# A change to a kernel

A Trainium2 kernel in raw Bass. Each change is traced through the code before it is run; then its result is given, and at the end why.

## The inputs

From the reference program:

~~~python
kernel_name = 'mk_cond_resid_d1_seqx_r4_1c5ae6'
~~~

The reference program's inputs, by name, type and shape:

~~~text
x: float32 [128, 64, 256]
cond_1024: float32 [128, 256]
L0_cond_w_q: float32 [256, 256]
L0_cond_b_q: float32 [256]
L0_cond_w_k: float32 [256, 256]
L0_cond_b_k: float32 [256]
L0_cond_w_v: float32 [256, 256]
L0_cond_b_v: float32 [256]
L0_cond_w_o: float32 [256, 256]
L0_cond_b_o: float32 [256]
L0_cond_w_f1: float32 [256, 1024]
L0_cond_b_f1: float32 [1024]
L0_cond_w_f2: float32 [1024, 256]
L0_cond_b_f2: float32 [256]
L0_cond_w_ada: float32 [256, 1536]
L0_cond_b_ada: float32 [1536]
~~~

## The kernel

This version passes the check below. Parts that the changes do not touch are left out, as marked.

~~~python
import math
from contextlib import ExitStack
import numpy as np
import concourse.bass as bass
from concourse import mybir
F32 = mybir.dt.float32
BF16 = mybir.dt.bfloat16
F16 = mybir.dt.float16
ALU = mybir.AluOpType
ACT = mybir.ActivationFunctionType
AX = mybir.AxisListType
P = 128
EPS = 1e-7
EPS2 = 1e-14
LN_TINY = 1e-18
LN_EPS = 1e-6
MAX_ARG = float(np.float32(1.0 - 1e-5))
AM = 0.5 * math.log((1 + MAX_ARG) / (1 - MAX_ARG))
QK_UP = 64.0
SERIES_BELOW = 0.25
def _beta(a, b):
    return math.exp(math.lgamma(a) + math.lgamma(b) - math.lgamma(a + b))
def after(eng, sem, count):
    if isinstance(count, int) and count <= 0:
        return
    eng.wait_ge(sem, count)
def build(nc, x, cond, w_q, b_q, w_k, b_k, w_v, b_v, w_o, b_o, w_f1, b_f1, w_f2, b_f2, w_ada, b_ada, out):
    B, S, D = x.shape
    FF = w_f1.shape[1]
    H = 16
    HD = D // H
    C = D // P
    FC = FF // P
    TB = P // S
    T = B // TB
    HALF = T // 2
    RATIO = _beta(HD / 2, 0.5) / _beta(D / 2, 0.5)
    G = H // 2
    VW = HD + 1
    NF = 3 * H + 3
    SCALE = 1.0 / math.sqrt(HD)
    assert TB == 2 and C == 2 and H == 16 and HD == 16
    with ExitStack() as ctx:
        def sb(name, shape, dt=F32):
            return ctx.enter_context(nc.sbuf_tensor(name, shape, dt))
        def ps(name, shape):
            return ctx.enter_context(nc.psum_tensor(name, shape, F32))
        def sem(name):
            return ctx.enter_context(nc.semaphore(name))
        mod_dram = nc.dram_tensor("mod_rows", (B, 3 * D), F32).ap()
        mod2_dram = nc.dram_tensor("mod2_rows", (T // 2, TB, 2, 2 * D), F32).ap()
        gate2_dram = nc.dram_tensor("gate2_rows", (T // 2, TB, 2, D), F32).ap()
        x_all = sb("x_all", [P, T, D])
        g_all = sb("g_all", [P, T, D])
        flat = g_all[:, :, :].rearrange("p t d -> p (t d)")
        at = [0]
        def scratch(n):
            at[0] += n
            return flat[:, at[0] - n:at[0]]
# ... lines 60 to 73 left out
        OUT_COLS = slice(P, P + D)
        NORM_COLS = slice(0, 4, 3)
# ... lines 76 to 106 left out
        qkT = sb("qkT", [P, 2, G, P], F16)
# ... lines 108 to 128 left out
        xa = sb("xa", [P, 2, D])
        gates2 = (gate[:, :, :], bqkv[:, 0:2 * D].rearrange("p (j d) -> p j d", j=2))
        mod_b = sb("mod_b", [P, 2, 2 * D])
        mods2 = (mod[:, :, :], mod_b[:, :, :])
        qk4s = (qk4[:, :, :, :, :], mod_b[:, :, :].rearrange("p j n -> p (j n)").bitcast(F16).rearrange(
            "p (a h r d) -> p a h r d", a=2, h=H, r=4))
        lnx2 = (lnx, t)
        t2 = qkT[:, :, :, :].rearrange("p a g n -> p (a g n)").bitcast(F32).rearrange(
            "p (k j d) -> p k j d", k=2, j=2)
        t2T = qk4[:, :, :, :, :].rearrange("p a h r d -> p (a h r d)").bitcast(F32).rearrange(
            "p (k j c n) -> p k j c n", k=2, j=2, c=C)
        t2s = pT[:, :, :, :].rearrange("p e g n -> p (e g n)").rearrange("p (k j d) -> p k j d", k=2, j=2)
        bias_left = xa[:, :, :].rearrange("p j d -> p (j d)")
# ... lines 142 to 161 left out
        p_qkv = ps("p_qkv", [P, 1024])
        p_s = ps("p_s", [P, 1024])
        s_bank = [p_s[:, 0:512], p_s[:, 512:1024], p_o[:, 0:512], p_o[:, 512:1024]]
        cond_in = sem("cond_in"); wada_in = sem("wada_in"); bada_in = sem("bada_in")
        w1_in = sem("w1_in"); w2_in = sem("w2_in"); b1_in = sem("b1_in")
# ... lines 167 to 180 left out
        rt_ready = sem("rt_ready"); ln_rows = sem("ln_rows"); ct_ready = sem("ct_ready")
        tT_psum = sem("tT_psum"); tT_ready = sem("tT_ready")
        qkv_psum = sem("qkv_psum"); u_ready = sem("u_ready"); u_squared = sem("u_squared")
        heads_summed = sem("heads_summed"); rows_summed = sem("rows_summed"); roots_ready = sem("roots_ready"); rlim_ready = sem("rlim_ready")
        ln_taken = sem("ln_taken"); y0_ready = sem("y0_ready"); newton = sem("newton"); fac_ready = sem("fac_ready");
        qk_ready = sem("qk_ready"); high_ready = sem("high_ready"); low_ready = sem("low_ready"); again_ready = sem("again_ready"); v_ready = sem("v_ready")
        rows_begun = sem("rows_begun"); qkT_in = sem("qkT_in")
        s_psum = sem("s_psum"); p_ready = sem("p_ready")
        attend_begun = sem("attend_begun"); o_psum = sem("o_psum"); rden_ready = sem("rden_ready"); o_ready = sem("o_ready")
        oT_psum = sem("oT_psum"); oT_ready = sem("oT_ready")
        z_psum = sem("z_psum"); z_ready = sem("z_ready"); zg_ready = sem("zg_ready")
        xg_summed = sem("xg_summed"); z_squared = sem("z_squared"); zg_squared = sem("zg_squared")
        stats_kept = sem("stats_kept")
# ... lines 194 to 210 left out
        def row(k):
            if k >= 26:
                return bn[:, :, :].rearrange("p t k -> p (t k)")[:, (k - 26) * T:(k - 25) * T]
            return arrays[:, k, :]
        x_t = x.rearrange("(t b) s d -> (b s) t d", b=TB)
        out_t = out.rearrange("(t b) s d -> (b s) t d", b=TB)
        def bcast(vec, n):
            return vec.rearrange("(a n) -> a n", a=1).broadcast_to([P, n])
        def mod_row(i, b, lo, hi):
            return mod_dram[bass.ds(TB * i + b, 1), lo:hi].broadcast_to([S, hi - lo])
        def pair_row(dram, i, b):
            row_ = dram[bass.ds(i, 1), b, :, :].rearrange("a j n -> a (j n)")
            return row_.broadcast_to([S, row_.shape[-1]])
        L_A, L_B, L_C, L_D, L_E, L_H, L_L, L_G = 0, 1, 2, 3, 4, 5, 6, 7
        FIRST = 8
        M_A, M_Q, M_B, M_N, M_P, M_D, M_O = 0, 1, 2, 6, 7, 8, 9
        TURN = 8
        GROUP = 4
        TAIL = 3
        FIN_STEPS = 15
        def run_slots(eng, slot, first, items, slots):
            for s in range(first):
                slot(s // 2, s % 2)
            with eng.Fori(first // 2, items // 2) as h:
                slot(h, 0)
                slot(h, 1)
            for s in range(items, slots):
                slot(s // 2, s % 2)
        def count(n):
            return min(n, T) if isinstance(n, int) else n
        def run_tiles(eng, slot):
            run_slots(eng, slot, FIRST, T, T + L_G)
        def run_pairs(eng, slot):
            for s in range(HALF + M_O):
                slot(s // TURN, s % TURN)
        def on(h, off, lag, items=T):
            return not isinstance(h, int) or 0 <= 2 * h + off - lag < items
        def at_start(h, off):
            return isinstance(h, int) and h == 0 and off == 0
        def on2(h, off, lag):
            return not isinstance(h, int) or 0 <= TURN * h + off - lag < HALF
        def on_sum(h, off, lag):
            return not isinstance(h, int) or 0 <= TURN * h + off - lag < HALF - TAIL
        def group_at(h, off, lag):
            if (off - lag) % GROUP or not on2(h, off, lag):
                return None
            return (TURN // GROUP) * h + (off - lag) // GROUP
        def parity(off, lag):
            return ((off - lag) % TURN) // GROUP
        block = ctx.enter_context(nc.Block())
        @block.sync
        def _(sp):
# ... lines 263 to 276 left out
            def slot(h, off):
                if on(h, off, L_A):
                    i, k = 2 * h + off, off % 2
                    after(sp, t_ready, i - 1)
                    for b in range(TB):
                        sp.dma_start(mod[S * b:S * b + S, k, :], mod_row(i, b, 0, 2 * D)).then_inc(mod_in[k], 16)
                if on(h, off, L_H):
                    i, k = 2 * h + off - L_H, (off - L_H) % 2
                    sp.wait_ge(again_ready, 2 * i + 2)
                    after(sp, s_psum, i)
                    sp.sem_inc(rows_begun, 1)
                    sp.dma_start(qkT[:, :, :, :].rearrange("p a g n -> p (a g) n"),
                                 qk4s[k].rearrange("p a h r d -> p (a h r d)"), transpose=True).then_inc(qkT_in, 16)
                if on(h, off, L_L):
                    i, k = 2 * h + off - L_L, (off - L_L) % 2
                    after(sp, zg_ready, i - 1)
                    for b in range(TB):
                        sp.dma_start(gate[S * b:S * b + S, k, :], mod_row(i, b, 2 * D, 3 * D)).then_inc(gate_in[k], 16)
            run_tiles(sp, slot)
# ... lines 296 to 323 left out
        def _(pool):
# ... lines 325 to 341 left out
            def token_root(i, k):
                pool.wait_ge(t_squared, i + 1)
                after(pool, ct_ready, i - 1)
                pool.tensor_tensor(rt[:, k:k + 1], ss_t[:, k:k + 1], c_mhalf[:, 0:1], ALU.pow).then_inc(rt_ready, 1)
            def head_roots(i):
                pool.wait_ge(y0_ready, i + 1)
                pool.wait_ge(rows_summed, i + 1)
                after(pool, roots_ready, i)
                pool.tensor_tensor(nw[:, 0, :], y0[:, :], y0[:, :], ALU.mult).then_inc(newton, 1)
                pool.wait_ge(newton, 4 * i + 1)
                pool.tensor_tensor(nw[:, 1, :], nw[:, 0, :], hs[:, :], ALU.mult).then_inc(newton, 1)
                pool.wait_ge(newton, 4 * i + 2)
                pool.tensor_tensor(nw[:, 2, :], nw[:, 1, :], c_three[:, :], ALU.subtract).then_inc(newton, 1)
                pool.wait_ge(newton, 4 * i + 3)
                pool.tensor_tensor(nw[:, 3, :], nw[:, 2, :], y0[:, :], ALU.mult).then_inc(newton, 1)
                pool.wait_ge(newton, 4 * i + 4)
                after(pool, fac_ready, i)
                pool.tensor_tensor(roots[:, :], nw[:, 3, :], c_fac[:, :], ALU.mult).then_inc(roots_ready, 1)
            def scale_v(i, k):
                pool.wait_ge(fac_ready, i + 1)
                pool.wait_ge(ones_set, 1)
                after(pool, o_psum, i - 1)
                pool.tensor_tensor(v[:, k, :, 0:HD], u[:, k, 2 * D:3 * D].rearrange("p (h d) -> p h d", d=HD),
                                   fac[:, 2 * H:3 * H].unsqueeze(2).broadcast_to([P, H, HD]), ALU.mult).then_inc(v_ready, 1)
            def low_parts(i, k):
                pool.wait_ge(high_ready, i + 1)
                pool.wait_ge(qk_ready, 2 * i + 2)
                after(pool, qkT_in, 16 * (i - 1))
                big = qk4s[k]
                low = bass.AP(big.tensor, big.offset + 2 * HD, [[8 * H * HD, P], [4 * H * HD - HD, 2], [4 * HD, H], [1, HD]])
                pool.tensor_tensor(low, qk[:, :].rearrange("p (a h d) -> p a h d", a=2, d=HD), big[:, :, :, 0, :],
                                   ALU.subtract).then_inc(low_ready, 1)
            def keep_stats(i, k):
                pool.wait_ge(z_squared, i + 1)
                pool.wait_ge(zg_squared, i + 1)
                pool.wait_ge(xg_summed, i + 1)
                pool.tensor_copy(stats[:, bass.ds(i, 1), :].rearrange("p a n -> p (a n)"), st[:, k, :]).then_inc(stats_kept, 1)
            def slot(h, off):
                if on(h, off, L_C):
                    token_root(2 * h + off - L_C, (off - L_C) % 2)
                if on(h, off, L_E):
                    low_parts(2 * h + off - L_E, (off - L_E) % 2)
                    scale_v(2 * h + off - L_E, (off - L_E) % 2)
                if on(h, off, L_D):
                    head_roots(2 * h + off - L_D)
                if on(h, off, L_G):
                    keep_stats(2 * h + off - L_G, (off - L_G) % 2)
            run_tiles(pool, slot)
            def token_roots2(i):
                pool.wait_ge(t2_squared, 2 * i + 2)
                after(pool, ct2_ready, i)
                pool.tensor_tensor(rt2[:, :], ss2[:, :], c_mhalf[:, 0:2], ALU.pow).then_inc(rt2_ready, 1)
            def inner_roots(i):
                pool.wait_ge(hh_ready, i + 1)
                after(pool, ch_ready, i)
                pool.tensor_tensor(rh[:, :], hh[:, :], c_mhalf[:, 0:2], ALU.pow).then_inc(rh_ready, 1)
            def output_roots(g, q):
                pool.wait_ge(ff_squared, 2 * GROUP * g + 2 * GROUP)
                after(pool, fin_step, FIN_STEPS * (g - 1) + 1)
                pool.tensor_tensor(rf[:, :], fst[:, q, 0, :], c_mhalf[:, :], ALU.pow).then_inc(rf_ready, 1)
            def norm_roots(g):
                pool.wait_ge(fin_step, FIN_STEPS * g + 4)
                pool.tensor_tensor(ina[:, :], fin[:, 3, :], c_mhalf[:, :], ALU.pow).then_inc(ina_ready, 1)
            def slot2(h, off):
                slots = TURN * h + off
                if on2(h, off, M_B):
                    inner_roots(slots - M_B)
                if group_at(h, off, M_N) is not None:
                    output_roots(group_at(h, off, M_N), parity(off, M_N))
                if on2(h, off, M_A):
                    token_roots2(slots - M_A)
                if group_at(h, off, M_N) is not None:
                    norm_roots(group_at(h, off, M_N))
# ... lines 415 to 433 left out
        def _(act):
# ... lines 435 to 450 left out
            def rsq():
                asked[0] += 1
                act.wait_ge(vec_asks, asked[0])
                act.activation(row(W1_), row(W0), ACT.Ln).then_inc(ln_rows, 1)
                rsqs[0] += 1
                act.wait_ge(ln_rows, rsqs[0])
                act.activation(row(W2_), row(W1_), ACT.Exp, scale=-0.5).then_inc(act_answers, 1)
            def elementwise(f, src, dst):
                asked[0] += 1
                act.wait_ge(vec_asks, asked[0])
                act.activation(row(dst), row(src), f).then_inc(act_answers, 1)
# ... lines 462 to 469 left out
            for m in range(C):
                act.activation(wff[:, m, OUT_COLS], p_s[:, m * 512:m * 512 + D], ACT.Copy).then_inc(ffw_made, 1)
                act.activation(wff[:, m, 3 * P * m:3 * P * m + P], s_bank[2 + m][:, m * P:m * P + P], ACT.Copy).then_inc(ffw_made, 1)
            act.activation(wff[:, 0, 3 * P:4 * P], s_bank[2][:, P:2 * P], ACT.Copy, scale=2.0).then_inc(ffw_made, 1)
            act.activation(bias_left[0:3, OUT_COLS], p_oz[0:3, 0:D], ACT.Copy).then_inc(ffw_made, 1)
            act.activation(bias_left[0:3, :].rearrange("p (b n) -> p b n", n=P)[:, NORM_COLS, :],
                           p_oz[0:3, D:2 * D].rearrange("p (b n) -> p b n", n=P), ACT.Copy, scale=2.0).then_inc(ffw_made, 1)
            def high_parts(i, k):
                act.wait_ge(qk_ready, 2 * i + 2)
                after(act, qkT_in, 16 * (i - 1))
                act.activation(qk4s[k][:, :, :, 0, :], qk[:, :].rearrange("p (a h d) -> p a h d", a=2, d=HD), ACT.Copy).then_inc(high_ready, 1)
            def evac_oT(i):
                act.wait_ge(oT_psum, i + 1)
                after(act, z_psum, i)
                act.activation(oT[:, :, :, :].rearrange("p e b s -> p b e s"), p_oz[:, 0:D].rearrange("p (b e s) -> p b e s", b=TB, e=2),
                               ACT.Copy).then_inc(oT_ready, 1)
            def evac_tT(i, k):
                act.wait_ge(tT_psum, i + 1)
                after(act, qkv_psum, i - 1)
                act.activation(tT[:, k, :, :].rearrange("p c n -> p (c n)"), p_t[:, 0:D], ACT.Copy).then_inc(tT_ready, 1)
            def square_u(i, k):
                act.wait_ge(u_ready, i + 1)
                after(act, heads_summed, i)
                act.activation(usq[:, :], u[:, k, :], ACT.Square).then_inc(u_squared, 1)
            def square_t(i, k):
                act.wait_ge(t_ready, i + 1)
                after(act, rt_ready, i - 1)
                after(act, t_squared, i)
                act.activation(junk[:, 0, :], t[:, :], ACT.Square, accum_out=ss_t[:, k:k + 1]).then_inc(t_squared, 1)
            def inverse_norms(i):
                act.wait_ge(rows_summed, i + 1)
                after(act, y0_ready, i)
                act.activation(lnh[:, :], hs[:, :], ACT.Ln, bias=c_tiny[:, 0:1]).then_inc(ln_taken, 1)
                act.wait_ge(ln_taken, i + 1)
                after(act, roots_ready, i)
                act.activation(y0[:, :], lnh[:, :], ACT.Exp, scale=-0.5).then_inc(y0_ready, 1)
            def square_z(i, k):
                act.wait_ge(z_ready, i + 1)
                after(act, stats_kept, i - 1)
                after(act, z_squared, i)
                act.activation(junk[:, 1, :], z[:, :], ACT.Square, accum_out=st[:, k, 0:1]).then_inc(z_squared, 1)
            def square_zg(i, k):
                act.wait_ge(zg_ready, i + 1)
                after(act, zg_squared, i)
                act.activation(junk[:, 2, :], g_all[:, bass.ds(i, 1), :].rearrange("p a d -> p (a d)"),
                               ACT.Square, accum_out=st[:, k, 3:4]).then_inc(zg_squared, 1)
            def exp_scores(i):
                act.wait_ge(s_psum, i + 1)
                after(act, o_psum, i)
                act.activation(pT[:, :, :, :].rearrange("p e g n -> p (e g n)"), p_s[:, :],
                               ACT.Exp, scale=SCALE / (QK_UP * QK_UP)).then_inc(p_ready, 1)
            def slot(h, off):
                if on(h, off, L_D):
                    square_u(2 * h + off - L_D, (off - L_D) % 2)
                if on(h, off, L_B):
                    evac_tT(2 * h + off - L_B, (off - L_B) % 2)
                if on(h, off, L_G):
                    square_z(2 * h + off - L_G, (off - L_G) % 2)
                if on(h, off, L_E):
                    high_parts(2 * h + off - L_E, (off - L_E) % 2)
                if on(h, off, L_A):
                    square_t(2 * h + off - L_A, (off - L_A) % 2)
                if on(h, off, L_D):
                    inverse_norms(2 * h + off - L_D)
                if on(h, off, L_L):
                    evac_oT(2 * h + off - L_L)
                if on(h, off, L_H):
                    exp_scores(2 * h + off - L_H)
                if on(h, off, L_G):
                    square_zg(2 * h + off - L_G, (off - L_G) % 2)
            run_tiles(act, slot)
            def scale_x(i, j):
                n = 2 * i + j
                after(act, x1_ready, n - 1)
                act.activation(xa[:, j, :], x_all[:, bass.ds(n, 1), :].rearrange("p a d -> p (a d)"), ACT.Copy,
                               scale=arrays[:, ALPHA, bass.ds(n, 1)]).then_inc(xa_ready, 1)
# ... lines 546 to 555 left out
            def square_t2(i, j, k):
                n = 2 * i + j
                act.wait_ge(t2_ready, n + 1)
                after(act, rt2_ready, i)
                after(act, t2_squared, n - 1)
                act.activation(junk2[:, 0, j, :], t2[:, k, j, :], ACT.Square, accum_out=ss2[:, j:j + 1]).then_inc(t2_squared, 1)
            def clip_rows(i, j, k):
                act.wait_ge(ct2_ready, i + 1)
                after(act, qf_ready, 2 * (i - 1))
                after(act, t2T_psum, i - 1)
                act.activation(t2s[:, k, j, :], t2[:, k, j, :], ACT.Copy, scale=ct2[:, k, j:j + 1]).then_inc(t2s_ready, 1)
            def evac_t2T(i, k):
                act.wait_ge(t2T_psum, i + 1)
                after(act, ff_psum, 2 * (i - 1))
                act.activation(t2T[:, k, :, :, :].rearrange("p j c n -> p (j c n)"), p_t[:, :], ACT.Copy).then_inc(t2T_ready, 1)
            def square_ff(i, j, q, col):
                n = 2 * i + j
                act.wait_ge(ff_ready, n + 1)
                after(act, ff_squared, n - 1)
                act.activation(junk2[:, 1, j, :], ff[:, j, :], ACT.Square, accum_out=fst[:, q, 0, col + j:col + j + 1]).then_inc(ff_squared, 1)
            def square_fg(i, j, r, q, col):
                n = 2 * i + j
                act.wait_ge(fg_ready, n + 1)
                after(act, fg_squared, n - 1)
                act.activation(junk2[:, 2, j, :], fgs[r][:, j, :], ACT.Square, accum_out=fst[:, q, 1, col + j:col + j + 1]).then_inc(fg_squared, 1)
            def tanh_norm(g):
                act.wait_ge(fin_step, FIN_STEPS * g + 5)
                act.activation(th[:, :], fin[:, 4, :], ACT.Tanh).then_inc(th_ready, 1)
            def diagonals(i, k, q, col, g):
                act.wait_ge(al2_ready, g + 1)
                act.wait_ge(be2_ready, g + 1)
                after(act, out_psum, i - 1)
                for j in range(2):
                    for n, fac2 in enumerate((al2, be2)):
                        act.activation(diags[k][j][n], ident[:, :], ACT.Copy, scale=fac2[:, q, col + j:col + j + 1]).then_inc(diag_ready, 1)
            def evac_out(i, k):
                act.wait_ge(out_psum, i + 1)
                act.activation(x_all[:, bass.ds(2 * i, 2), :].rearrange("p a d -> p (a d)"), s_bank[2 + k][:, :], ACT.Copy).then_inc(out_ready, 1)
# ... lines 594 to 623 left out
        def _(pe):
# ... lines 625 to 631 left out
            for k in range(FC // 2):
                after(pe, w1T_made, k - 1)
                for m in range(4):
                    fc, c = 2 * k + m // 2, m % 2
                    mm = pe.transpose(s_bank[2 + k % 2][:, m * P:m * P + P], w1[:, c, fc * P:fc * P + P], ident[:, :])
                mm.then_inc(w1T_psum, 1)
            pe.wait_ge(wada_in, 16)
            pe.wait_ge(scale_plus, 2)
# ... lines 640 to 642 left out
            for n, bank in enumerate((p_qkv[:, 0:512], p_qkv[:, 512:1024], p_oz[:, :])):
                for c in range(C):
                    pe.matmul(bank, condT[:, c, :], wada[:, c, n * 512:n * 512 + 512], start=c == 0, stop=False)
                mm = pe.matmul(bank, one_row, bada[:, n * 512:n * 512 + 512], start=False, stop=True)
            mm.then_inc(ada_psum, 1)
            pe.wait_ge(w1T_made, FC // 2)
            pe.wait_ge(w2_in, 16)
            pe.wait_ge(b1rep_made, 2)
            pe.wait_ge(ada_made, 2)
            def inner_sum(dst, lhs, rhs):
                for fc in range(FC):
                    mm = pe.matmul(dst, lhs(fc), rhs(fc), start=fc == 0, stop=fc == FC - 1)
                return mm
# ... lines 656 to 665 left out
            def transpose_t(i):
                pe.wait_ge(t_ready, i + 1)
                after(pe, tT_ready, i)
                for c in range(C):
                    mm = pe.transpose(p_t[:, c * P:c * P + P], t[:, c * P:c * P + P], ident[:, :])
                mm.then_inc(tT_psum, 1)
            def output_waits(i):
                pe.wait_ge(o_ready, i + 1)
                after(pe, z_ready, i)
            def transpose_o(i):
                for b in range(TB):
                    mm = pe.transpose(p_oz[:, b * P:b * P + P], o[:, b, :, :].rearrange("p g d -> p (g d)"), ident[:, :])
                mm.then_inc(oT_psum, 1)
            def project_o(i):
                pe.wait_ge(oT_ready, i + 1)
                for c in range(C):
                    mm = pe.matmul(p_oz[:, 0:D], oT[:, c, :, :].rearrange("p b s -> p (b s)"), wo[:, c, :], start=c == 0, stop=c == C - 1)
                mm.then_inc(z_psum, 1)
            def scores_wait(i):
                pe.wait_ge(qkT_in, 16 * i + 16)
                after(pe, p_ready, i)
            def scores(i):
                for g in range(G):
                    for e in range(2):
                        rows = slice(64 * e, 64 * e + 64)
                        for b in range(TB):
                            tok = slice(S * b, S * b + S)
                            col = 512 * e + S * g
                            mm = pe.matmul(p_s[tok, col:col + S], qkT[rows, 1, g, tok], qkT[rows, 0, g, tok], start=True, stop=True,
                                           skip_group_check=True)
                mm.then_inc(s_psum, 1)
            def qkv(i, k, a):
                if a == 0:
                    pe.wait_ge(tT_ready, i + 1)
                    after(pe, u_ready, i)
                for c in range(C):
                    mm = pe.matmul(p_qkv[:, a * D:a * D + D], tT[:, k, c, :], wqkv[:, c, a * D:a * D + D], start=c == 0, stop=c == C - 1)
                return mm
            def attend(i, k):
                pe.wait_ge(p_ready, i + 1)
# ... lines 706 to 708 left out
                for g in range(G):
                    for b in range(TB):
                        keys = slice(S * b, S * b + S)
                        for e in range(2):
                            col = 512 * b + g * VW
                            mm = pe.matmul(p_o[S * e:S * e + S, col:col + VW], pT[keys, e, g, :], v[keys, k, 2 * g + e, :],
                                           start=True, stop=True, skip_group_check=True)
                mm.then_inc(o_psum, 1)
            def slot(h, off):
                if isinstance(h, int) and 2 * h + off == 2:
                    pe.wait_ge(ffw_made, 8)
                if on(h, off, L_B):
# ... lines 721 to 726 left out
                    attend(2 * h + off - L_L, (off - L_L) % 2)
                if on(h, off, L_C):
                    qkv(i, k, 2).then_inc(qkv_psum, 1)
                if on(h, off, L_L):
                    output_waits(2 * h + off - L_L)
                if on(h, off, L_H):
                    scores_wait(2 * h + off - L_H)
                if on(h, off, L_L):
                    transpose_o(2 * h + off - L_L)
                if on(h, off, L_H):
                    scores(2 * h + off - L_H)
                if on(h, off, L_L):
                    project_o(2 * h + off - L_L)
            run_tiles(pe, slot)
            def transpose_t2(i, k):
                pe.wait_ge(t2s_ready, 2 * i + 2)
                after(pe, t2T_ready, i)
                for m in range(4):
                    mm = pe.transpose(p_t[:, m * P:m * P + P], t2s[:, k, m // 2, (m % 2) * P:(m % 2) * P + P], ident[:, :])
                mm.then_inc(t2T_psum, 1)
            def inner_start(i, k):
                after(pe, qf_ready, 2 * (i - 1))
                after(pe, ff_ready, 2 * (i - 1))
                for j in range(2):
                    pe.matmul((p_qkv, p_s)[k][:, 512 * j:512 * j + 512], ones16[:, :], ff_bias[:, :], start=True, stop=False)
            def inner(i, j, k):
                pe.wait_ge(t2T_ready, i + 1)
                for c in range(C):
                    mm = pe.matmul((p_qkv, p_s)[k][:, 512 * j + c * P:512 * j + 512], t2T[:, k, j, c, :], wff[:, c, c * P:2 * D],
                                   start=False, stop=c == C - 1)
                mm.then_inc(ff_psum, 1)
            def add_up(i, k, r):
                pe.wait_ge(diag_ready, 4 * i + 4)
                pe.wait_ge(fg_ready, 2 * i + 2)
                after(pe, out_ready, i - 1)
                for j in range(2):
                    acc = s_bank[2 + k][:, j * D:j * D + D]
                    xt, x1 = (big[:, bass.ds(2 * i + j, 1), :].rearrange("p a d -> p (a d)") for big in (x_all, g_all))
                    pe.matmul(acc, ident[:, :], xt, start=True, stop=False)
                    pe.matmul(acc, diags[k][j][0], x1, start=False, stop=False)
                    mm = pe.matmul(acc, diags[k][j][1], fgs[r][:, j, :], start=False, stop=True)
                mm.then_inc(out_psum, 1)
            def slot2(h, off):
                slots = TURN * h + off
                if on_sum(h, off, M_O):
                    add_up(slots - M_O, (off - M_O) % 2, (off - M_O) % TURN)
                if on2(h, off, M_Q):
                    i, k = slots - M_Q, (off - M_Q) % 2
                    transpose_t2(i, k)
                    inner_start(i, k)
                    for j in range(2):
                        inner(i, j, k)
# ... lines 779 to 782 left out
        def _(dve):
# ... lines 784 to 800 left out
            def step(ins):
                ins.then_inc(vec_step, 1)
                steps[0] += 1
                dve.wait_ge(vec_step, steps[0])
            def tt(dst, a, b, f):
                step(dve.tensor_tensor(row(dst), row(a), row(b), f))
            def ts(dst, a, s1, f1_, s2=None, f2_=None):
                if f2_ is None:
                    step(dve.tensor_scalar(row(dst), row(a), s1, None, f1_))
                else:
                    step(dve.tensor_scalar(row(dst), row(a), s1, s2, f1_, f2_))
            def stt(dst, a, s1, b, f1_, f2_):
                step(dve.scalar_tensor_tensor(out=row(dst), in0=row(a), scalar=s1, in1=row(b), op0=f1_, op1=f2_))
            def ask():
                dve.drain().then_inc(vec_asks, 1)
                asks[0] += 1
            def take():
                dve.wait_ge(act_answers, asks[0])
            def take_rsq(dst):
                take()
                tt(W3, W2_, W2_, ALU.mult)
                stt(W3, W3, -0.5, W0, ALU.mult, ALU.mult)
                stt(dst, W3, 1.5, W2_, ALU.add, ALU.mult)
            def log_map_argument():
                take_rsq(W4)
                tt(W5, W0, W4, ALU.mult)
                ts(W5, W5, MAX_ARG, ALU.min)
                ts(W6, W5, -1.0, ALU.mult, 1.0, ALU.add)
                step(dve.reciprocal(row(W6), row(W6)))
                stt(W7, W5, 1.0, W6, ALU.add, ALU.mult)
                ask()
            def log_map_series():
                tt(W9, W5, W5, ALU.mult)
                ts(W10, W9, 1.0 / 15, ALU.mult)
                for m in (13, 11, 9, 7, 5, 3):
                    stt(W10, W10, 1.0 / m, W9, ALU.add, ALU.mult)
                stt(W10, W10, 1.0, W5, ALU.add, ALU.mult)
                tt(W10, W10, W4, ALU.mult)
            def log_map_norm(var):
                take()
                stt(W8, W8, 0.5, W4, ALU.mult, ALU.mult)
                tt(W10, W10, W8, ALU.subtract)
                stt(W10, W5, SERIES_BELOW, W10, ALU.is_lt, ALU.mult)
                tt(W12, W8, W10, ALU.add)
                tt(W0, W12, W12, ALU.mult)
                stt(W0, var, 0.0, W0, ALU.max, ALU.mult)
                ts(W0, W0, LN_EPS, ALU.add)
                ask()
            def scale_of_norm(dst):
                take_rsq(W4)
                tt(dst, W12, W4, ALU.mult)
            def tile_of(big, i):
                return big[:, bass.ds(i, 1), :].rearrange("p a d -> p (a d)")
            def modulate(i, k, half):
                dve.wait_ge(mod_in[k], 32 * half + 32)
                after(dve, t_ready, i)
                dve.scalar_tensor_tensor(out=lnx[:, :], in0=tile_of(x_all, i), scalar=arrays[:, MEAN, bass.ds(i, 1)],
                                         in1=mod[:, k, D:2 * D], op0=ALU.subtract, op1=ALU.mult).then_inc(ln_half, 1)
# ... lines 859 to 898 left out
            def shift_t(i, k):
                dve.wait_ge(ln_half, i + 1)
                after(dve, tT_psum, i)
                after(dve, t_squared, i)
                dve.scalar_tensor_tensor(out=t[:, :], in0=lnx[:, :], scalar=arrays[:, R1, bass.ds(i, 1)],
                                         in1=mod[:, k, 0:D], op0=ALU.mult, op1=ALU.add).then_inc(t_ready, 1)
            def clip_t(i, k):
                dve.wait_ge(rt_ready, i + 1)
                after(dve, u_ready, i - 1)
                dve.tensor_scalar(ct[:, k:k + 1], rt[:, k:k + 1], AM, 1.0, ALU.mult, ALU.min).then_inc(ct_ready, 1)
            def project(i, k):
                dve.wait_ge(qkv_psum, i + 1)
                dve.wait_ge(ct_ready, i + 1)
                after(dve, qk_ready, 2 * i - 2)
                after(dve, v_ready, i - 1)
                after(dve, u_squared, i - 1)
                dve.scalar_tensor_tensor(out=u[:, k, :], in0=p_qkv[:, 0:3 * D], scalar=ct[:, k:k + 1],
                                         in1=bqkv[:, :], op0=ALU.mult, op1=ALU.add).then_inc(u_ready, 1)
            def sum_squares(i):
                dve.wait_ge(u_squared, i + 1)
                after(dve, roots_ready, i)
                dve.tensor_reduce(hs[:, 0:3 * H], usq[:, :].rearrange("p (a d) -> p a d", d=HD), AX.X, ALU.add).then_inc(heads_summed, 1)
            def sum_rows(i):
                dve.wait_ge(heads_summed, i + 1)
                dve.tensor_reduce(hs[:, 3 * H:NF], hs[:, 0:3 * H].rearrange("p (a h) -> p a h", h=H), AX.X, ALU.add).then_inc(rows_summed, 1)
            def softmax_sums(i):
                dve.wait_ge(o_psum, i + 1)
                after(dve, o_ready, i)
                dve.reciprocal(rden[:, :, :], p_oh[:, :, :, HD]).then_inc(rden_ready, 1)
            def normalise(i):
                dve.wait_ge(rden_ready, i + 1)
                after(dve, oT_psum, i)
                dve.tensor_tensor(o[:, :, :, :], p_oh[:, :, :, 0:HD],
                                  rden[:, :, :].unsqueeze(3).broadcast_to([P, TB, G, HD]), ALU.mult).then_inc(o_ready, 1)
            def add_bo(i):
                dve.wait_ge(z_psum, i + 1)
                after(dve, z_squared, i)
                after(dve, zg_ready, i)
                dve.tensor_tensor(z[:, :], p_oz[:, 0:D], bo[:, :], ALU.add).then_inc(z_ready, 1)
            def gate_z(i, k, half):
                dve.wait_ge(z_ready, i + 1)
                dve.wait_ge(gate_in[k], 32 * half + 32)
                after(dve, stats_kept, i - 1)
                dve.scalar_tensor_tensor(out=tile_of(g_all, i), in0=z[:, :], scalar=1.0, in1=gate[:, k, :],
                                         op0=ALU.mult, op1=ALU.mult, accum_out=st[:, k, 1:2]).then_inc(zg_ready, 1)
            def dot_x(i, k):
                dve.wait_ge(zg_ready, i + 1)
                after(dve, xg_summed, i)
                dve.scalar_tensor_tensor(out=junk[:, 3, :], in0=tile_of(x_all, i), scalar=1.0, in1=tile_of(g_all, i),
                                         op0=ALU.mult, op1=ALU.mult, accum_out=st[:, k, 2:3]).then_inc(xg_summed, 1)
            def limit(i):
                dve.wait_ge(roots_ready, i + 1)
                after(dve, fac_ready, i)
                dve.tensor_tensor(rlim[:, :], roots[:, 3 * H:NF], c_lim[:, :], ALU.min).then_inc(rlim_ready, 1)
            def factors(i):
                dve.wait_ge(rlim_ready, i + 1)
                after(dve, qk_ready, 2 * i)
                after(dve, v_ready, i)
                dve.tensor_tensor(fac[:, :].rearrange("p (a h) -> p a h", a=3),
                                  roots[:, 0:3 * H].rearrange("p (a h) -> p a h", a=3),
                                  rlim[:, :].unsqueeze(2).broadcast_to([P, 3, H]), ALU.min).then_inc(fac_ready, 1)
            def scale_qk(i, k):
                dve.wait_ge(fac_ready, i + 1)
                after(dve, low_ready, i)
                for a in range(2):
                    part = slice(a * D, a * D + D)
                    dve.tensor_tensor(qk[:, part].rearrange("p (h d) -> p h d", d=HD), u[:, k, part].rearrange("p (h d) -> p h d", d=HD),
                                      fac[:, a * H:a * H + H].unsqueeze(2).broadcast_to([P, H, HD]), ALU.mult).then_inc(qk_ready, 1)
            def repeat_parts(i, k):
                dve.wait_ge(high_ready, i + 1)
                dve.wait_ge(low_ready, i + 1)
                after(dve, qkT_in, 16 * (i - 1))
                q4, k4 = (qk4s[k][:, a, :, :, :].rearrange("p h (y z) d -> p h y z d", y=2) for a in range(2))
                dve.tensor_copy(q4[:, :, :, 1, :], q4[:, :, :, 0, :]).then_inc(again_ready, 1)
                dve.tensor_copy(k4[:, :, 1, :, :], k4[:, :, 0, :, :]).then_inc(again_ready, 1)
            def slot(h, off):
                if on(h, off, L_E):
                    limit(2 * h + off - L_E)
                if on(h, off, L_A) and not at_start(h, off):
                    modulate(2 * h + off - L_A, (off - L_A) % 2, h + (off - L_A) // 2)
                if on(h, off, L_E):
                    factors(2 * h + off - L_E)
                    scale_qk(2 * h + off - L_E, (off - L_E) % 2)
                if on(h, off, L_A):
                    shift_t(2 * h + off - L_A, (off - L_A) % 2)
# ... lines 984 to 987 left out
                    softmax_sums(2 * h + off - L_L)
                if on(h, off, L_C):
                    clip_t(2 * h + off - L_C, (off - L_C) % 2)
                if on(h, off, L_L):
                    normalise(2 * h + off - L_L)
                if on(h, off, L_E):
                    repeat_parts(2 * h + off - L_E, (off - L_E) % 2)
                if on(h, off, L_C):
                    project(2 * h + off - L_C, (off - L_C) % 2)
                if on(h, off, L_G):
                    gate_z(2 * h + off - L_G, (off - L_G) % 2, h + (off - L_G) // 2)
                    dot_x(2 * h + off - L_G, (off - L_G) % 2)
                if isinstance(h, int) and 2 * h + off == T + L_L - 1:
                    split_ff_bias()
                if on(h, off, L_L):
# ... lines 1003 to 1005 left out
            def first_sum(i, j):
                n = 2 * i + j
                dve.wait_ge(xa_ready, n + 1)
                g = tile_of(g_all, n)
                dve.scalar_tensor_tensor(out=g, in0=g, scalar=arrays[:, BETA, bass.ds(n, 1)], in1=xa[:, j, :],
                                         op0=ALU.mult, op1=ALU.add).then_inc(x1_ready, 1)
            def scale_t2(i, j, k, half):
                n = 2 * i + j
                dve.wait_ge(mod2_in[k], 32 * half + 32)
                dve.wait_ge(x1_ready, n + 1)
                after(dve, t2_ready, n - 1)
                dve.scalar_tensor_tensor(out=lnx2[j][:, :], in0=tile_of(g_all, n), scalar=arrays[:, MEAN1, bass.ds(n, 1)],
                                         in1=mods2[k][:, j, D:2 * D], op0=ALU.subtract, op1=ALU.mult).then_inc(ln2_half, 1)
            dve.wait_ge(stats_kept, T)
# ... lines 1020 to 1074 left out
            def shift_t2(i, j, k):
                n = 2 * i + j
                dve.wait_ge(ln2_half, n + 1)
                after(dve, t2s_ready, n - 3)
                after(dve, t2_squared, n - 3)
                dve.scalar_tensor_tensor(out=t2[:, k, j, :], in0=lnx2[j][:, :], scalar=arrays[:, R2, bass.ds(n, 1)],
                                         in1=mods2[k][:, j, 0:D], op0=ALU.mult, op1=ALU.add).then_inc(t2_ready, 1)
            def clip_t2(i, k):
                dve.wait_ge(rt2_ready, i + 1)
                after(dve, t2s_ready, 2 * (i - 1))
                dve.tensor_scalar(ct2[:, k, :], rt2[:, :], AM, 1.0, ALU.mult, ALU.min).then_inc(ct2_ready, 1)
            def inner_square(i, j, k):
                n = 2 * i + j
                dve.wait_ge(ff_psum, n + 1)
                after(dve, qf_ready, n - 1)
                after(dve, hh_ready, i)
                dve.scalar_tensor_tensor(out=junk2[:, 3, j, :].rearrange("p (b n) -> p b n", n=P), in0=(p_qkv, p_s)[k][:, 512 * j:512 * j + 512].rearrange("p (b n) -> p b n", n=P)[:, NORM_COLS, :],
                                         scalar=1.0, in1=t2s[:, k, j, :].rearrange("p (b n) -> p b n", n=P), op0=ALU.mult, op1=ALU.mult,
                                         accum_out=qf[:, j:j + 1]).then_inc(qf_ready, 1)
            def inner_norm(i):
                dve.wait_ge(qf_ready, 2 * i + 2)
                after(dve, rh_ready, i)
                dve.tensor_scalar(hh[:, :], qf[:, :], bb[:, 0:1], 0.0, ALU.add, ALU.max).then_inc(hh_ready, 1)
            def inner_factors(i):
                dve.wait_ge(rh_ready, i + 1)
                after(dve, ff_ready, 2 * i)
                dve.tensor_scalar(ch[:, :], rh[:, :], AM, 1.0, ALU.mult, ALU.min).then_inc(ch_ready, 1)
            def mlp_output(i, j, k):
                n = 2 * i + j
                dve.wait_ge(ch_ready, i + 1)
                after(dve, ff_squared, n - 1)
                after(dve, fg_ready, n - 1)
                dve.scalar_tensor_tensor(out=ff[:, j, :], in0=(p_qkv, p_s)[k][:, 512 * j + P:512 * j + P + D], scalar=ch[:, j:j + 1],
                                         in1=b2[:, :], op0=ALU.mult, op1=ALU.add).then_inc(ff_ready, 1)
            def gate_mlp(i, j, k, r, half):
                n = 2 * i + j
                dve.wait_ge(ff_ready, n + 1)
                dve.wait_ge(gate2_in[k], 32 * half + 32)
                after(dve, out_psum, i - (TURN - 1))
                dve.tensor_tensor(fgs[r][:, j, :], ff[:, j, :], gates2[k][:, j, :], ALU.mult).then_inc(fg_ready, 1)
            def dot_x1(i, j, r, q, col):
                n = 2 * i + j
                dve.wait_ge(fg_ready, n + 1)
                after(dve, xf_summed, n - 1)
                dve.scalar_tensor_tensor(out=junk[:, j, :], in0=tile_of(g_all, n), scalar=1.0, in1=fgs[r][:, j, :],
                                         op0=ALU.mult, op1=ALU.mult, accum_out=fst[:, q, 2, col + j:col + j + 1]).then_inc(xf_summed, 1)
            def fin_op(g, k, ins):
                ins.then_inc(fin_step, 1)
                dve.wait_ge(fin_step, FIN_STEPS * g + (k + 1))
            def output_norms(g, q):
                dve.wait_ge(rf_ready, g + 1)
                dve.wait_ge(fg_squared, 2 * GROUP * g + 2 * GROUP)
                after(dve, th_ready, g)
                after(dve, ina_ready, g)
                cf, f = fin[:, 0, :], lambda k: fin[:, k, :]
                fin_op(g, 0, dve.tensor_scalar(cf, rf[:, :], AM, 1.0, ALU.mult, ALU.min))
                fin_op(g, 1, dve.tensor_tensor(f(1), cf, cf, ALU.mult))
                fin_op(g, 2, dve.tensor_tensor(f(2), f(1), fst[:, q, 1, :], ALU.mult))
                fin_op(g, 3, dve.tensor_scalar(f(3), f(2), EPS2, None, ALU.add))
            def output_root(g):
                dve.wait_ge(ina_ready, g + 1)
                fin_op(g, 4, dve.tensor_tensor(fin[:, 4, :], fin[:, 3, :], ina[:, :], ALU.mult))
# ... lines 1137 to 1157 left out
            def tail_sums(i):
                dve.wait_ge(al2_ready, HALF // GROUP)
                dve.wait_ge(be2_ready, HALF // GROUP)
                q, r, col = (i // GROUP) % 2, i % TURN, 2 * (i % GROUP)
                for j in range(2):
                    n, half_sum = 2 * i + j, 2 * (i - (HALF - TAIL)) + j
                    dve.scalar_tensor_tensor(out=tile_of(g_all, n), in0=tile_of(g_all, n), scalar=al2[:, q, col + j:col + j + 1],
                                             in1=tile_of(x_all, n), op0=ALU.mult, op1=ALU.add).then_inc(tail_half, 1)
                    dve.wait_ge(tail_half, half_sum + 1)
                    dve.scalar_tensor_tensor(out=tile_of(x_all, n), in0=fgs[r][:, j, :], scalar=be2[:, q, col + j:col + j + 1],
                                             in1=tile_of(g_all, n), op0=ALU.mult, op1=ALU.add).then_inc(tail_ready, 1)
            def slot2(h, off):
                slots = TURN * h + off
# ... lines 1171 to 1208 left out
_WEIGHTS = ["w_q", "b_q", "w_k", "b_k", "w_v", "b_v", "w_o", "b_o", "w_f1", "b_f1", "w_f2", "b_f2", "w_ada", "b_ada"]
_INS = ["x", "cond_1024"] + ["L0_cond_" + n for n in _WEIGHTS]
def kernel(**inputs):
# ... lines 1212 to 1215 left out
    for name in _INS:
        a = np.ascontiguousarray(inputs[name])
        arrays[f"in_{name}"] = a
        args.append(nc.dram_tensor(f"in_{name}", a.shape, mybir.dt.from_np(a.dtype), kind="ExternalInput").ap())
    out = nc.dram_tensor("out", inputs["x"].shape, F32, kind="ExternalOutput").ap()
# ... lines 1221 to 1224 left out
~~~

## The check

Each version is built for the chip and then run in the instruction-level simulator with its race detector on. The run must end, and the outputs must be finite and agree with the reference within bounds. A version can fail by a data race, a semaphore race, a deadlock, NaN or inf, wrong values, a read of memory that it has not written, or a refusal by the build. The simulator fills memory that was never written with NaN and refuses most reads of bytes that still belong to an earlier tile. The race detector takes semaphore waits and drains, with what follows from them, as order. Queue order serves between TensorE's matmuls and transposes, except in the row-tile case below; on another engine it does not order a compute instruction's write after an earlier compute instruction's read, whatever the distance. It also counts as data races, when nothing orders them, two engines on one PSUM bank and 32-partition quadrant, reads included; two matmuls from different row tiles of one tiling mode into one bank and quadrant; and two Pool instructions in which different Q7 cores both read or both write the same 16 partitions, the cores being counted from each operand's start partition. A wait on an engine's compute instruction covers its earlier compute instructions. Most reads of SBUF or PSUM bytes last written under another tensor's name are refused, padding included.

## Change 1, to the kernel above

~~~diff
--- before.py
+++ after.py
@@ -132,6 +132,8 @@
         mods2 = (mod[:, :, :], mod_b[:, :, :])
         qk4s = (qk4[:, :, :, :, :], mod_b[:, :, :].rearrange("p j n -> p (j n)").bitcast(F16).rearrange(
             "p (a h r d) -> p a h r d", a=2, h=H, r=4))
+        qkTs = (qkT[:, :, :, :], g_all[:, T - 4:T, :].rearrange("p t d -> p (t d)").bitcast(F16).rearrange(
+            "p (a g n) -> p a g n", a=2, g=G))
         lnx2 = (lnx, t)
         t2 = qkT[:, :, :, :].rearrange("p a g n -> p (a g n)").bitcast(F32).rearrange(
             "p (k j d) -> p k j d", k=2, j=2)
@@ -247,6 +249,8 @@
             return not isinstance(h, int) or 0 <= 2 * h + off - lag < items
         def at_start(h, off):
             return isinstance(h, int) and h == 0 and off == 0
+        def last_tile(h, off, lag):
+            return isinstance(h, int) and 2 * h + off - lag == T - 1
         def on2(h, off, lag):
             return not isinstance(h, int) or 0 <= TURN * h + off - lag < HALF
         def on_sum(h, off, lag):
@@ -283,9 +287,10 @@
                 if on(h, off, L_H):
                     i, k = 2 * h + off - L_H, (off - L_H) % 2
                     sp.wait_ge(again_ready, 2 * i + 2)
-                    after(sp, s_psum, i)
+                    if last_tile(h, off, L_H):
+                        sp.wait_ge(s_psum, i)
                     sp.sem_inc(rows_begun, 1)
-                    sp.dma_start(qkT[:, :, :, :].rearrange("p a g n -> p (a g) n"),
+                    sp.dma_start(qkTs[0 if last_tile(h, off, L_H) else k].rearrange("p a g n -> p (a g) n"),
                                  qk4s[k].rearrange("p a h r d -> p (a h r d)"), transpose=True).then_inc(qkT_in, 16)
                 if on(h, off, L_L):
                     i, k = 2 * h + off - L_L, (off - L_L) % 2
@@ -684,14 +689,14 @@
             def scores_wait(i):
                 pe.wait_ge(qkT_in, 16 * i + 16)
                 after(pe, p_ready, i)
-            def scores(i):
+            def scores(i, rows_of):
                 for g in range(G):
                     for e in range(2):
                         rows = slice(64 * e, 64 * e + 64)
                         for b in range(TB):
                             tok = slice(S * b, S * b + S)
                             col = 512 * e + S * g
-                            mm = pe.matmul(p_s[tok, col:col + S], qkT[rows, 1, g, tok], qkT[rows, 0, g, tok], start=True, stop=True,
+                            mm = pe.matmul(p_s[tok, col:col + S], rows_of[rows, 1, g, tok], rows_of[rows, 0, g, tok], start=True, stop=True,
                                            skip_group_check=True)
                 mm.then_inc(s_psum, 1)
             def qkv(i, k, a):
@@ -734,7 +739,7 @@
                 if on(h, off, L_L):
                     transpose_o(2 * h + off - L_L)
                 if on(h, off, L_H):
-                    scores(2 * h + off - L_H)
+                    scores(2 * h + off - L_H, qkTs[0 if last_tile(h, off, L_H) else (off - L_H) % 2])
                 if on(h, off, L_L):
                     project_o(2 * h + off - L_L)
             run_tiles(pe, slot)
@@ -938,6 +943,8 @@
             def gate_z(i, k, half):
                 dve.wait_ge(z_ready, i + 1)
                 dve.wait_ge(gate_in[k], 32 * half + 32)
+                if i >= T - 4:
+                    dve.wait_ge(s_psum, T - 2)
                 after(dve, stats_kept, i - 1)
                 dve.scalar_tensor_tensor(out=tile_of(g_all, i), in0=z[:, :], scalar=1.0, in1=gate[:, k, :],
                                          op0=ALU.mult, op1=ALU.mult, accum_out=st[:, k, 1:2]).then_inc(zg_ready, 1)
~~~

### Trace

1. The hunks in order.
 - Hunk 1: `qkTs` pairs `qkT` with a view of `g_all[:, T - 4:T, :]`, bitcast to F16.
 - Hunk 2: helper `last_tile`, true only for an int `h` and tile T-1.
 - Hunk 3: on sp, `after(sp, s_psum, i)` remains only for the last tile. The transposing DMA writes `qkTs[k]`, or buffer 0 for the last tile. It still increments the single `qkT_in` by 16.
 - Hunk 4: `scores(i, rows_of)` reads the buffer it is given.
 - Hunk 5: the caller passes the same choice.
 - Hunk 6: `gate_z` adds `if i >= T - 4: dve.wait_ge(s_psum, T - 2)`.

2. Size and shape of the view. `qkT` is [P, 2, 8, 128] F16, which is 4096 bytes per partition. Four tiles of `g_all` hold 4·256·4 = 4096 bytes. The merged "(t d)" run is contiguous, so 2048 F16 elements split exactly into a=2, g=8, n=128. The start lies (T-4)·1024 bytes into the row, which keeps the tensor's own alignment to 32 bytes. The dtype is 2-byte, the destination is SBUF and the issuer is SP, so the transpose's operand is legal. No space is added.

3. Parity. L_H = 5, so tile i is handled in slot i+5 and k = (off-5)%2 = i%2. Tile 0 uses `qkT`, tile 1 `g_all`, tile 2 `qkT`. T is even, so T-1 is odd and is redirected to 0, while T-3 is the last user of the `g_all` view. Tile T-1 sits in slot T+4, which `run_slots` emits statically, so `last_tile` sees an int there. sp and pe make the same choice, and names agree between writer and reader.

4. Does DMA i overwrite a buffer that scores(i-2) still reads, now that the `s_psum` wait is gone? sp waits `again_ready` ≥ 2i+2, from repeat_parts(i) in dve slot i+4. Earlier in that slot dve runs softmax_sums(i-2), with `dve.wait_ge(o_psum, i + 1)`, here o_psum ≥ i-1. attend(i-2) waits `p_ready`, and exp_scores(i-2) waits `s_psum` ≥ i-1. So scores(i-2) is finished before DMA i starts. For i = 2 this is softmax_sums(0) in slot 6, whose o_psum ≥ 1 covers scores(0). The last tile goes to buffer 0 after T-2 and keeps `sp.wait_ge(s_psum, i)` = T-1. The data reuse is ordered.

5. Does gate_z meet the borrowed tiles? Writes to tiles T-4..T-1 occur in slots T+3..T+6, all static. The wait s_psum ≥ T-2 covers scores 0..T-3, including the last reader of the view. scores(T-3) runs in pe slot T+2 and does not need gate_z(T-4), so this static wait makes no cycle. dot_x and square_zg read a tile only after its gate_z. Earlier tiles do not touch the region.

6. The preamble also carves scratch from `g_all`, and its extents are left out. The first DMA into the view is tile 1. It follows project(1), hence qkv(1) in pe slot 3, after `pe.wait_ge(ffw_made, 8)`. That covers the weight products; the unseen scratch is not pursued.

7. The added `if i >= T - 4` may also meet a non-int `i`, should dve's slots run through `Fori`; the lines that run them are left out. Inside `Fori`, i = 2h+off-7 would be a loop expression; elsewhere the code guards such tests with `isinstance`. Should the comparison be truthy, dve in slot 8 would wait s_psum ≥ T-2 for tile 1, and for a long T pe could not get there without dve. Should it raise, the build stops. What the builder does with it is not visible in these lines, so this stays an open risk and not the basis of the verdict.

8. Removed wait, second role. In the old code DMA i waited s_psum ≥ i, so scores(i-1) had finished. scores_wait(i-1) has `pe.wait_ge(qkT_in, 16 * i + 16)`, here 16i, so DMA i-1 had landed too. At most one transpose was in flight on `qkT_in`. Does anything still provide that?
 - repeat_parts(i), low_parts(i) and high_parts(i) wait qkT_in ≥ 16(i-1), covering DMAs 0..i-2 at most.
 - softmax_sums(i-2) reaches scores(i-2), hence DMA i-2.
 - normalise(i-2) waits oT_psum ≥ i-2, from pe slot i+3.
 - shift_t(i+4) waits tT_psum ≥ i+4. L_B = 1 puts transpose_t(i+3) in pe slot i+4, ahead of scores_wait(i-1) in the printed part of that slot.
 - act ran exp_scores(i-2) in slot i+3, before high_parts(i).
 - sp's own slot waits are t_ready ≥ i+4 and, earlier, zg_ready for much older tiles.
 None reaches DMA i-1. Part of dve's slot is left out, but sum_squares(i+1) and sum_rows(i+1) depend only on the u chain.

9. Concrete trip, i = 1. DMA 0 starts on again_ready ≥ 2 into `qkT`. DMA 1 starts on again_ready ≥ 4 into the `g_all` view. repeat_parts(1) waits `after(dve, qkT_in, 0)`, which is nothing, and softmax_sums(-1) does not exist. DMA 0 and DMA 1 may both be in flight while pe waits qkT_in ≥ 16 for scores(0). A middle trip i = 10 is alike: DMA 9 and DMA 10 overlap, and pe waits for 160 on behalf of DMA 9.

10. Can queue order on SP save it? The Trainium skill's DMA page says completion is not FIFO per issuing engine. It warns that when two DMAs in flight share one semaphore, a wait for the earlier one's total can be met by the later one's engine increments, and asks for one semaphore per in-flight slot. The data buffer was doubled; `qkT_in` was not. By contrast `mod_in[k]` and `gate_in[k]` are split by parity.

11. Consequence. scores(0)'s wait for 16 can be met by increments of DMA 1 mixed with those of DMA 0, so pe may read `qkT` before it is filled. The waits of high_parts, low_parts and repeat_parts at 16(i-1) are ambiguous too, since DMA i-1 can be counted for DMA i-2. The lost transfer order would also appear as unordered data, but the cause is a wait that different increments can meet.

12. Weighing. Buffer geometry, reuse and the tail are closed by steps 2 to 5. The shared `qkT_in` is exposed from the first pair of tiles, and no printed line orders the two DMAs. The possible symbolic comparison of step 7 is the competing risk, as a hang or a refusal. The forecast is a semaphore race on `qkT_in`.

Verdict before the run: it fails with a semaphore race (chance of passing: 10 in 100).

### Result

The version failed with a semaphore race.

~~~text
SemaphoreRace: SP (I-98) increments semaphore 165:qkT_in from 16 to 32 and is not ordered after PE (I-3060)'s wait for it >= 16, which can be met by SP (I-92) (incremented it to 16) and also by this update: on hardware the wait may pass after either.
~~~

## Trying a fix

Steps 8 to 11 found this fault: PE (I-3060)'s wait for `qkT_in` >= 16 is scores_wait(0). SP (I-92) is DMA 0, which takes 165:qkT_in to 16; SP (I-98) is DMA 1, whose rise from 16 to 32 has lost its order. A wait on the previous transfer's count supplies it.

~~~diff
--- before.py
+++ after.py
@@ -290,4 +290,5 @@
                     if last_tile(h, off, L_H):
                         sp.wait_ge(s_psum, i)
+                    after(sp, qkT_in, 16 * i)
                     sp.sem_inc(rows_begun, 1)
                     sp.dma_start(qkTs[0 if last_tile(h, off, L_H) else k].rearrange("p a g n -> p (a g) n"),
@@ -944,5 +945,5 @@
                 dve.wait_ge(z_ready, i + 1)
                 dve.wait_ge(gate_in[k], 32 * half + 32)
-                if i >= T - 4:
+                if isinstance(i, int) and i >= T - 4:
                     dve.wait_ge(s_psum, T - 2)
                 after(dve, stats_kept, i - 1)
~~~

DMA i now starts after all 16·i increments, so each wait on `qkT_in` counts finished transfers only; scores(i-1) may still overlap DMA i in the other buffer. The new wait is weaker than the removed `s_psum` wait, so it adds no cycle. The `isinstance` guard would keep the `T - 2` wait out of a `Fori`, where a truthy comparison would deadlock, should dve's slots run in one. The main risk left is unseen scratch in the last four tiles of `g_all`. Chance of passing: 85 in 100.

The patched version passed the check.

The run confirms that ordering each transfer after the previous one's full count closes the race; the patched version was not run on a chip. It orders more than one semaphore per buffer would, for it gives up two transposes in flight, while a transfer may still run beside the previous tile's scores. The `isinstance` guard was not run alone, so its need is unproven. No other printed place needs mending.

## Why change 1 failed

The rule is in the message, and the Trainium skill's DMA page agrees: with two DMAs in flight on one semaphore, engine completions of the later one can fill the earlier one's count. Before the change, `after(sp, s_psum, i)` made DMA i follow scores(i-1), whose wait on `qkT_in` had passed. So a chip could read `qkT` before it is filled; this was not run.

The trace in hindsight. The forecast was right. Steps 8 to 10 decided it: the removed wait's second role, the first pair of transfers, and the single semaphore. Step 9's numbers hold: `again_ready` ≥ 2 and ≥ 4, PE waiting for 16.

Step 6 left the unseen scratch open; the patched version keeps the `g_all` view and passes, so that is no fault for the check. Step 7 left open whether `if i >= T - 4` meets a loop expression. The failing version was built and reached the simulator, so the comparison did not raise. Step 8 rested partly on a dve slot that is partly left out; the message bears it out.

To carry over. When a DMA destination is double-buffered and the wait that kept one transfer in flight is removed, check each wait on a completion semaphore that the transfers share. An increment that the wait does not count must be ordered after the wait, or after the increments that it counts. Letting each transfer wait for the previous one's full count gives that order. So does a semaphore per in-flight slot, with every waiter counting per slot, where each slot's next transfer already follows its last.
